# A change to a kernel

A Trainium2 kernel in raw Bass. Each change is traced through the code before it is run; then its result is given, and at the end why.

## The inputs

From the reference program:

~~~python
kernel_name = 'mk_prb_d2_jaxref_r8_40acb0'
~~~

The reference program's inputs, by name, type and shape:

~~~text
L0_attn_x: float32 [4, 512, 128]
L0_attn_W_disp: float32 [128, 256]
L0_attn_W_val: float32 [128, 128]
L0_attn_rel_pos_emb: float32 [64, 16]
L0_attn_W_strain: float32 [16, 16]
L0_attn_W_pos: float32 [16, 16]
L0_attn_W_bond: float32 [16, 1]
L0_attn_W_dmg: float32 [16, 16]
L0_attn_b_dmg: float32 [16]
L0_attn_W_dmg_out: float32 [16, 1]
L0_attn_b_dmg_out: float32 [1]
L0_attn_W_cproj: float32 [128, 128]
L0_ffn_scale: float32 [128]
L0_ffn_gate_w: float32 [16, 128]
L0_ffn_gate_b: float32 [16]
L0_ffn_mlp1_w: float32 [16, 256, 128]
L0_ffn_mlp1_b: float32 [16, 256]
L0_ffn_mlp2_w: float32 [16, 128, 128]
L0_ffn_mlp2_b: float32 [16, 128]
L1_attn_w_qkv: float32 [128, 384]
L1_attn_w_out: float32 [128, 128]
L1_ffn_rw1: float32 [128, 512]
L1_ffn_rb1: float32 [512]
L1_ffn_rw2: float32 [512, 8]
L1_ffn_rb2: float32 [8]
L1_ffn_W1: float32 [8, 128, 512]
L1_ffn_b1: float32 [8, 512]
L1_ffn_W2: float32 [8, 512, 128]
L1_ffn_b2: float32 [8, 128]
~~~

## The kernel

This version passes the check below. Parts that the changes do not touch are left out, as marked.

~~~python
from contextlib import ExitStack
import concourse.bass as bass
from concourse import mybir
F32 = mybir.dt.float32
F32R = mybir.dt.float32r
ALU = mybir.AluOpType
ACT = mybir.ActivationFunctionType
AX = mybir.AxisListType
P = 128
B, T, C = 4, 512, 128
NT = T // P
TT = B * NT
H0, BD, HS = 16, 16, 8
WIN = 64
G = 2
HG = H0 // G
PAD = WIN - 1
TP = PAD + T + 1
JQ = WIN // 4
E0, K0, I0 = 16, 4, 128
LIMIT, ALPHA = 7.0, 1.702
H1, HD = 16, 8
HQ = 4
E1, K1, FF = 8, 2, 512
FQ = FF // P
EPS = 1e-5
MASKED = -3.0e38
RING = 4
SCALE1 = float(C) ** -0.5
class Count:
    def __init__(self, sem):
        self.sem, self.n = sem, 0
    def inc(self, instruction, by=1):
        instruction.then_inc(self.sem, by)
        self.n += by
        return self.n
def chain_of(engine, count):
    def link(instruction):
        engine.wait_ge(count.sem, count.inc(instruction))
    return link
def dram_rows(tensor, offset, dims):
    return bass.AP(tensor=tensor.tensor, offset=tensor.offset + offset, ap=dims)
def build(nc, t_in, out):
    ctx = ExitStack()
    with ctx:
        def sb(name, shape, dt=F32, where=ctx):
            return where.enter_context(nc.sbuf_tensor(name, shape, dt))
        def psum(name, shape, where=ctx):
            return where.enter_context(nc.psum_tensor(name, shape, F32))
        def sem(name):
            return ctx.enter_context(nc.semaphore(name))
        ident = sb("ident", [P, P])
        ACC = sb("ACC", [P, TT, C])
        nhalf = sb("nhalf", [P, TT])
        stats = sb("stats", [P, TT, 6])
        mv = sb("mv", [P, TT, 2])
        rstd = sb("rstd", [P, TT])
        with ExitStack() as l0:
            first_layer(nc, t_in, l0, sb, psum, sem, ident, ACC, nhalf, stats, mv, rstd)
        with ExitStack() as l1:
            second_layer(nc, t_in, out, l1, sb, psum, sem, ident, ACC, nhalf, stats, mv, rstd)
# ... lines 62 to 64 left out
        last = v.max(m8[:, t, :], scores[:, t, :])
# ... lines 66 to 79 left out
    need = small[:, 1, :].unsqueeze(2).to_broadcast(full)
# ... lines 81 to 89 left out
def first_layer(nc, t_in, l0, sb, psum, sem, ident, ACC, nhalf, stats, mv, rstd):
# ... lines 91 to 93 left out
    tT = sb("tT", [P, B, T], F32, l0)
    w1T = sb("w1T", [P, E0, I0], F32, l0)
    w2T = sb("w2T", [P, E0, C], F32, l0)
    b1T = sb("b1T", [P, E0], F32, l0)
    route = sb("route", [P, TT, E0], F32, l0)
    wad = sb("wad", [P, G, 2, P], F32, l0)
    PT = sb("PT", [P, WIN], F32, l0)
    lred = sb("lred", [P, 2, 4, 32], F32, l0)
    mz = sb("mz", [P, JQ, WIN], F32, l0)
    bdmg = sb("bdmg", [P, 1], F32, l0)
    bdo = sb("bdo", [P, 1], F32, l0)
    wval = sb("wval", [P, C], F32, l0)
    wcp = sb("wcp", [P, G, C], F32, l0)
    lones = sb("lones", [P, 4, 32], F32, l0)
    AD = sb("AD", [P, 2, B, TP], F32, l0)
    attT = sb("attT", [P, G, 2, T], F32, l0)
    vp = sb("vp", [P, 8, HG, 32], F32, l0)
    Z = sb("Z", [P, JQ, T], F32, l0)
    d_x = [sem(f"d_x{b}") for b in range(B)]
    d_attn_w, d_gate_w, d_mlp_w, d_band0 = sem("d_attn_w"), sem("d_gate_w"), sem("d_mlp_w"), sem("d_band0")
    band = nc.dram_tensor("band", [2, 2, 32, 64, P], F32, kind="Internal").ap()
    with ExitStack() as su:
        X = sb("X", [P, TT, C], F32, su)
        XN = sb("XN", [P, TT, C], F32, su)
        TF = sb("TF", [P, TT, C], F32, su)
# ... lines 119 to 135 left out
        ones8 = sb("ones8", [P, HG], F32, su)
        mt = sb("mt", [WIN, WIN], F32, su)
        mt2 = sb("mt2", [WIN, JQ, 32, 4], F32, su)
        zero = sb("zero", [P, 2048], F32, su)
        ss = sb("ss", [P, TT], F32, su)
        r2 = sb("r2", [P, TT], F32, su)
        gsc = sb("gsc", [P, TT, E0], F32, su)
# ... lines 143 to 149 left out
        S = [psum(f"su{i}", [P, 512], su) for i in range(8)]
        block = su.enter_context(nc.Block())
# ... lines 152 to 161 left out
        def _(sp):
            for b in range(B):
                sp.dma_start(X[:, NT * b:NT * b + NT, :], x[:, NT * b:NT * b + NT, :]).then_inc(d_x[b], 16)
            wd = t_in["L0_attn_W_disp"]
            with nc.allow_non_contiguous_dma(reason="small weights"):
                sp.dma_start(wdisp[:], wd.rearrange("k (g n) -> k g n", g=G)).then_inc(d_attn_w, 16)
                for s, n in enumerate(("L0_attn_W_strain", "L0_attn_W_dmg")):
                    sp.dma_start(wrep[:, s, :], dram_rows(t_in[n], 0, [[0, HG], [BD, BD], [1, BD]])).then_inc(d_attn_w, 16)
                for s, n in enumerate(("L0_attn_W_bond", "L0_attn_W_dmg_out")):
                    sp.dma_start(wcol[:, s:s + 1], dram_rows(t_in[n], 0, [[0, HG], [1, BD], [1, 1]])).then_inc(d_attn_w, 16)
                sp.dma_start(bdmg[:], dram_rows(t_in["L0_attn_b_dmg"], 0, [[0, HG], [1, BD], [1, 1]])).then_inc(d_attn_w, 16)
                sp.dma_start(bdo[:], dram_rows(t_in["L0_attn_b_dmg_out"], 0, [[0, P], [1, 1]])).then_inc(d_attn_w, 16)
                sp.dma_start(rel[:], t_in["L0_attn_rel_pos_emb"]).then_inc(d_attn_w, 16)
                sp.dma_start(wpos[:], dram_rows(t_in["L0_attn_W_pos"], 0, [[BD, BD], [0, HG], [1, BD]])).then_inc(d_attn_w, 16)
                sp.dma_start(wval[:], t_in["L0_attn_W_val"]).then_inc(d_attn_w, 16)
                for half in range(2):
                    sp.dma_start(wcp[64 * half:64 * half + 64, :, :],
                                 t_in["L0_attn_W_cproj"].rearrange("(g r) n -> r g n", g=G)).then_inc(d_attn_w, 16)
                sp.dma_start(gw[:], t_in["L0_ffn_gate_w"]).then_inc(d_gate_w, 16)
                sp.dma_start(gb[:], dram_rows(t_in["L0_ffn_gate_b"], 0, [[0, P], [1, E0]])).then_inc(d_gate_w, 16)
                sp.dma_start(scl[:], dram_rows(t_in["L0_ffn_scale"], 0, [[1, P], [1, 1]])).then_inc(d_gate_w, 16)
                sp.dma_start(w1r[:], dram_rows(t_in["L0_ffn_mlp1_w"], 0, [[2 * C, I0], [2 * I0 * C, E0], [1, C]])).then_inc(d_mlp_w, 16)
                sp.dma_start(w2r[:], t_in["L0_ffn_mlp2_w"].rearrange("e h i -> h e i")).then_inc(d_mlp_w, 16)
                sp.dma_start(b1r[:], t_in["L0_ffn_mlp1_b"]).then_inc(d_mlp_w, 16)
                sp.dma_start(b2r[:], t_in["L0_ffn_mlp2_b"]).then_inc(d_mlp_w, 16)
            sp.wait_ge(zero_ready, 1)
            flat = band.rearrange("a k n r s -> (a k n r s)").rearrange("(p f) -> p f", p=P)
            for i in range(4):
                sp.dma_start(flat[:, 2048 * i:2048 * i + 2048], zero[:]).then_inc(d_band0, 16)
            sp.wait_ge(d_band0, 64)
        @block.gpsimd
        def _(pool):
            link = chain_of(pool, s_pool)
            link(pool.memset(ident[:], 0.0))
            pool.affine_select(out=ident[:], in_=ident[:], compare_op=ALU.not_equal, fill=1.0, base=0,
                               pattern=[[-1, P]], channel_multiplier=1).then_inc(const_ready, 1)
            pool.memset(nhalf[:], -0.5)
            link(pool.memset(ones8[:], 1.0))
            link(pool.affine_select(out=mask8[:], in_=ones8[:], compare_op=ALU.is_ge, fill=0.0, base=0,
                                    pattern=[[-BD, HG]], channel_multiplier=1))
            pool.affine_select(out=mask8[:], in_=mask8[:], compare_op=ALU.is_ge, fill=0.0, base=BD - 1,
                               pattern=[[BD, HG]], channel_multiplier=-1).then_inc(const_ready, 1)
            link(pool.memset(zero[:], 0.0))
            link(pool.affine_select(out=mt[:], in_=zero[0:WIN, 0:WIN], compare_op=ALU.is_ge, fill=MASKED,
                                    base=-PAD, pattern=[[1, WIN]], channel_multiplier=1))
            pool.tensor_copy(mt2[:], mt[:].rearrange("t (q j) -> t q j", j=4).unsqueeze(2).to_broadcast([WIN, JQ, 32, 4])
                             ).then_inc(mt_ready, 1)
            pool.memset(lones[:], 0.0)
            link(pool.memset(vp[:], 0.0))
            for hh in range(4):
                last = pool.memset(lones[:, hh, 8 * hh:8 * hh + 8], 1.0)
            link(last)
            pool.memset(AD[:, :, :, 0:PAD], 0.0)
            pool.memset(AD[:, :, :, PAD + T:TP], 0.0)
            pool.memset(xnT[:, :, 0:PAD], 0.0)
            pool.memset(xnT[:, :, PAD + T:TP], 0.0).then_inc(zero_ready, 1)
            pool.wait_ge(mv_ready, 1)
            link(pool.tensor_scalar(rstd[:], mv[:, :, 1], EPS, 1.0, ALU.add, ALU.mult))
            pool.tensor_tensor(rstd[:], rstd[:], nhalf[:], ALU.pow).then_inc(rstd_ready, 1)
            pool.wait_ge(ss_ready, 1)
            link(pool.tensor_scalar(r2[:], ss[:], 1.0 / C, EPS, ALU.mult, ALU.add))
            pool.tensor_tensor(r2[:], r2[:], nhalf[:], ALU.pow).then_inc(r2_ready, 1)
        @block.vector
        def _(v):
# ... lines 226 to 240 left out
            for s in range(2):
                for a in range(4):
                    last = v.tensor_scalar(lred[:, s, a, a:32:4], mask8[:], wcol[:, s:s + 1], None, ALU.mult)
            v.tensor_scalar(bdo[:], bdo[:], 0.5, None, ALU.mult).then_inc(blk_ready, 1)
            v.wait_ge(rstd_ready, 1)
            for t in range(TT):
                last = v.tensor_scalar(XN[:, t, :], X[:, t, :], mv[:, t, 0:1], rstd[:, t:t + 1], ALU.subtract, ALU.mult)
# ... lines 248 to 278 left out
        def _(act):
            for b in range(B):
                act.wait_ge(xnT_pe, b + 1)
                act.copy(xnT[:, b, PAD:PAD + T], S[2 + b][:, :]).then_inc(xnT_sb, 1)
            act.wait_ge(wt_pe, 1)
            act.copy(wdispT[:], S[6][:, 0:G * P]).then_inc(wt_sb, 1)
            act.wait_ge(wad_pe, 1)
            act.copy(wad[:], S[7][:]).then_inc(wad_sb, 1)
            act.wait_ge(d_gate_w, 48)
            for b in range(B):
                act.wait_ge(tT_pe, b + 1)
                act.activation(tT[:, b, :], S[2 + b][:, :], ACT.Copy, scale=scl[:, 0:1]).then_inc(tT_sb, 1)
            act.wait_ge(exp_ready, 1)
            act.activation(route[:], route[:], ACT.Exp).then_inc(exp_done, 1)
            for i in range(8):
                act.wait_ge(mlp_pe, i + 1)
                dst, e = (w1T, 4 * i) if i < 4 else (w2T, 4 * i - 16)
                act.activation(dst[:, e:e + 4, :].rearrange("p e c -> p (e c)"), S[6 + i % 2][:, :], ACT.Copy,
                               scale=1.0 if i < 4 else (LIMIT + 1.0) / 2).then_inc(mlp_sb, 1)
            for i in range(4):
                act.wait_ge(mzt_pe, i + 1)
                act.copy(mz[:, 4 * i:4 * i + 4, :].rearrange("p q t -> p (q t)"), S[4 + i % 2][:, 0:256]).then_inc(mzt_sb, 1)
# ... lines 301 to 368 left out
    items_reduced, banks_free = sem("items_reduced"), sem("banks_free")
    strain_ready, gelu_done, th_ready = sem("strain_ready"), sem("gelu_done"), sem("th_ready")
    w1_staged, h_ready, xg_ready, sig_ready, s_ready, y_ready, y_used = (
        sem(n) for n in ("w1_staged", "h_ready", "xg_ready", "sig_ready", "s_ready", "y_ready", "y_used"))
    ad_pe, ad_sb = sem("ad_pe"), sem("ad_sb")
    zm_ready, zt_ready, mx_ready, zs_ready, ex_ready = (sem(n) for n in ("zm_ready", "zt_ready", "mx_ready", "zs_ready", "ex_ready"))
    d_out = [sem("d_skew0"), sem("d_skew1")]
    d_in = [sem("d_band_in0"), sem("d_band_in1")]
    band_pe, band_act, band_dve, vw_pe, vw_sb, nd_pe, rc_ready, att_ready = (
        sem(n) for n in ("band_pe", "band_act", "band_dve", "vw_pe", "vw_sb", "nd_pe", "rc_ready", "att_ready"))
    cp_pe = sem("cp_pe")
    for g in range(G):
        with ExitStack() as lp:
            ring = sb(f"ring{g}", [P, RING, 2, B, T], F32, lp)
            xg = sb(f"xg{g}", [P, 2, T], F32, lp)
            t2 = sb(f"t2{g}", [P, 2, T], F32, lp)
            w1s = sb(f"w1s{g}", [P, I0], F32, lp)
            LG = psum(f"LG{g}", [P, 2, 2, T], lp)
            PH = psum(f"PH{g}", [P, 2, T], lp)
            PY = psum(f"PY{g}", [P, 2, 4, C], lp)
            block = lp.enter_context(nc.Block())
            N0 = g * WIN
            Q0 = g * JQ
            U0 = g * 32
            @block.gpsimd
            def _(pool):
                if g == 0:
                    pool.sem_inc(items_reduced, RING)
                    pool.sem_inc(banks_free, 2)
                    pool.sem_inc(y_used, 2)
                    pool.sem_inc(xg_ready, 1)
                def stage(it):
                    pool.tensor_copy(w1s[:], w1T[:, bass.ds(HG * g + it, 1), :]).then_inc(w1_staged, 1)
                stage(0)
                with pool.Fori(0, 7) as it:
                    pool.wait_ge(h_ready, U0 + 4 * it + 4)
                    stage(it + 1)
            @block.vector
            def _(v):
                for i in range(4):
                    v.wait_ge(ad_pe, 8 * g + 2 * i + 2)
                    v.tensor_copy(AD[:, i // 2, 2 * (i % 2) + 1, PAD:PAD + T], LG[:, i % 2, 1, :]).then_inc(ad_sb, 1)
                v.wait_ge(ad_sb, 8 * g + 8)
                def item(n, j):
                    slot = n % RING
                    v.wait_ge(items_reduced, N0 + j + 1)
                    for s, extra in ((0, PT[:, bass.ds(j, 1)]), (1, bdmg[:, 0:1])):
                        v.scalar_tensor_tensor(out=ring[:, slot, s, :, :], in0=AD[:, s, :, bass.ds(j, T)], scalar=extra,
                                               in1=AD[:, s, :, PAD:PAD + T], op0=ALU.add, op1=ALU.subtract
                                               ).then_inc(strain_ready, 1)
                def logits(par, q):
                    v.wait_ge(th_ready, Q0 + q + 1)
                    zq = Z[:, bass.ds(q, 1), :].rearrange("p o t -> p (o t)")
                    v.scalar_tensor_tensor(out=zq, in0=zq, scalar=-5.0, in1=LG[:, par, 0, :], op0=ALU.mult, op1=ALU.add
                                           ).then_inc(banks_free, 1)
                def glu_in(c, it, u):
                    v.wait_ge(h_ready, u + 1)
                    v.tensor_scalar(xg[:, c % 2, :], PH[:, c % 2, :], b1T[:, bass.ds(HG * g + it, 1)], LIMIT,
                                    ALU.add, ALU.min).then_inc(xg_ready, 1)
                def glu_out(c, u):
                    v.wait_ge(sig_ready, u + 1)
                    v.scalar_tensor_tensor(out=xg[:, c % 2, :], in0=t2[:, c % 2, :], scalar=1.0, in1=xg[:, c % 2, :],
                                           op0=ALU.add, op1=ALU.mult).then_inc(s_ready, 1)
                def combine(c, it, u):
                    v.wait_ge(y_ready, u + 1)
                    for i in range(4):
                        a = ACC[:, 4 * c + i, :]
                        ins = v.scalar_tensor_tensor(out=a, in0=PY[:, c % 2, i, :], scalar=route[:, 4 * c + i, bass.ds(HG * g + it, 1)],
                                                     in1=a, op0=ALU.mult, op1=ALU.add)
                    ins.then_inc(y_used, 1)
                def body(it, last=False):
                    j, u = 8 * it, U0 + 4 * it
                    glu_in(0, it, u)
                    item(2, j + 2)
                    glu_out(0, u)
                    item(3, j + 3)
                    glu_in(1, it, u + 1)
                    item(4, j + 4)
                    combine(0, it, u)
                    glu_out(1, u + 1)
                    item(5, j + 5)
                    logits(0, 2 * it)
                    glu_in(2, it, u + 2)
                    item(6, j + 6)
                    combine(1, it, u + 1)
                    glu_out(2, u + 2)
                    glu_in(3, it, u + 3)
                    item(7, j + 7)
                    combine(2, it, u + 2)
                    glu_out(3, u + 3)
                    if not last:
                        item(0, j + 8)
                        item(1, j + 9)
                    combine(3, it, u + 3)
                    logits(1, 2 * it + 1)
                item(0, 0)
                item(1, 1)
                with v.Fori(0, 7) as it:
                    body(it)
                body(7, True)
            @block.scalar
            def _(act):
                for i in range(4):
                    act.wait_ge(ad_pe, 8 * g + 2 * i + 1)
                    act.copy(AD[:, i // 2, 2 * (i % 2), PAD:PAD + T], LG[:, i % 2, 0, :]).then_inc(ad_sb, 1)
                def gelu(n, j):
                    slot = n % RING
                    act.wait_ge(strain_ready, 2 * (N0 + j) + 2)
                    act.activation(ring[:, slot], ring[:, slot], ACT.Gelu).then_inc(gelu_done, 1)
                def tanh(par, q):
                    act.wait_ge(items_reduced, RING + N0 + 4 * q + 4)
                    act.activation(Z[:, bass.ds(q, 1), :].rearrange("p o t -> p (o t)"), LG[:, par, 1, :], ACT.Tanh, bias=bdo[:, 0:1], scale=0.5).then_inc(th_ready, 1)
                def sig(c, u):
                    act.wait_ge(xg_ready, u + 2)
                    act.activation(t2[:, c % 2, :], xg[:, c % 2, :], ACT.Tanh, scale=ALPHA / 2).then_inc(sig_ready, 1)
                def body(it, last=False):
                    j, u = 8 * it, U0 + 4 * it
                    sig(0, u)
                    gelu(1, j + 1)
                    gelu(2, j + 2)
                    sig(1, u + 1)
                    gelu(3, j + 3)
                    gelu(4, j + 4)
                    tanh(0, 2 * it)
                    gelu(5, j + 5)
                    sig(2, u + 2)
                    gelu(6, j + 6)
                    sig(3, u + 3)
                    gelu(7, j + 7)
                    if not last:
                        gelu(0, j + 8)
                    tanh(1, 2 * it + 1)
                gelu(0, 0)
                with act.Fori(0, 7) as it:
                    body(it)
                body(7, True)
            @block.tensor
            def _(pe):
                for i in range(8):
                    s, b = i // 4, i % 4
                    bank = LG[:, (i // 2) % 2, i % 2, :]
                    if i >= 4:
                        pe.wait_ge(ad_sb, 8 * g + 4)
                    pe.matmul(bank, wad[:, g, s, :], xnT[:, b, PAD:PAD + T], start=True, stop=True).then_inc(ad_pe, 1)
                pe.wait_ge(ad_sb, 8 * g + 8)
                def reduce(n, j, q):
                    slot, par = n % RING, (n // 4) % 2
                    if n % 4 == 0:
                        pe.wait_ge(banks_free, Q0 + q + 1)
                    pe.wait_ge(gelu_done, N0 + j + 1)
                    for s in range(2):
                        for b in range(B):
                            mm = pe.matmul(LG[32 * b:32 * b + 32, par, s, :], lred[:, s, n % 4, :], ring[:, slot, s, b, :],
                                           start=(n % 4 == 0), stop=(n % 4 == 3))
                    mm.then_inc(items_reduced, 1)
                def hidden(c, u, staged):
                    pe.wait_ge(w1_staged, staged)
                    pe.wait_ge(xg_ready, u)
                    pe.matmul(PH[:, c % 2, :], w1s[:], tT[:, c, :], start=True, stop=True).then_inc(h_ready, 1)
                def expert_out(c, it, u):
                    pe.wait_ge(s_ready, u + 1)
                    pe.wait_ge(y_used, u + 1)
                    for i in range(4):
                        mm = pe.matmul(PY[:, c % 2, i, :], xg[:, c % 2, P * i:P * i + P], w2T[:, bass.ds(HG * g + it, 1), :].rearrange("p o c -> p (o c)"),
                                       start=True, stop=True)
                    mm.then_inc(y_ready, 1)
                def body(it, last=False):
                    j, u, w = 8 * it, U0 + 4 * it, HG * g + it + 1
                    reduce(0, j, 2 * it)
                    hidden(1, u + 1, w)
                    expert_out(0, it, u)
                    reduce(1, j + 1, 2 * it)
                    reduce(2, j + 2, 2 * it)
                    hidden(2, u + 2, w)
                    expert_out(1, it, u + 1)
                    reduce(3, j + 3, 2 * it)
                    hidden(3, u + 3, w)
                    reduce(4, j + 4, 2 * it + 1)
                    expert_out(2, it, u + 2)
                    reduce(5, j + 5, 2 * it + 1)
                    if not last:
                        hidden(0, u + 4, w + 1)
                    reduce(6, j + 6, 2 * it + 1)
                    expert_out(3, it, u + 3)
                    reduce(7, j + 7, 2 * it + 1)
                hidden(0, U0, HG * g + 1)
                with pe.Fori(0, 7) as it:
                    body(it)
                body(7, True)
        with ExitStack() as sm:
            zs = sb(f"zs{g}", [P, 2, 32, JQ, 4], F32, sm)
            wide = sb(f"wide{g}", [P, 2, 32, P], F32, sm)
            wtT = sb(f"wtT{g}", [P, 32, P], F32, sm)
            mx = sb(f"mx{g}", [P, 2, 32], F32, sm)
            rc = sb(f"rc{g}", [P, 2, P], F32, sm)
            ZT = psum(f"ZT{g}", [P, JQ, P], sm)
            W = [psum(f"W{g}{i}", [P, 4, P], sm) for i in range(4)]
# ... lines 566 to 570 left out
                    weigh(ti)
                    gather(ti - 1)
                gather(NT - 1)
            @block.sync
            def _(sp):
                for ti in range(NT):
                    m, par = M0 + ti, ti % 2
                    sp.wait_ge(ex_ready, m + 1)
                    for k in range(2):
                        dst = dram_rows(band, (par * 2 + k) * 32 * 64 * P, [[P + 1, 64], [64 * P, 32], [1, WIN]])
                        sp.dma_start(dst, zs[64 * k:64 * k + 64, par].rearrange("r n q j -> r n (q j)")).then_inc(d_out[par], 16)
                    sp.wait_ge(d_out[par], 32 * (m // 2 + 1))
                    if ti >= 2:
                        sp.wait_ge(band_pe, 8 * (m - 1))
                    for k in range(2):
                        sp.dma_start(wide[64 * k:64 * k + 64, par], band[par, k].rearrange("n r s -> r n s")).then_inc(d_in[par], 16)
            @block.vector
            def _(v):
                zh = Z[:, :, 0:WIN]
                v.tensor_tensor(zh, zh, mz[:], ALU.add).then_inc(zm_ready, 1)
                def weigh(ti):
                    m, par = M0 + ti, ti % 2
                    v.wait_ge(zt_ready, m + 1)
                    zt = ZT[:].rearrange("p q (n j) -> p n q j", j=4)
                    v.tensor_reduce(mx[:, par], zt, AX.XY, ALU.max).then_inc(mx_ready, 1)
                    v.wait_ge(mx_ready, m + 1)
                    if ti >= 2:
                        v.wait_ge(d_out[par], 32 * (m // 2))
                    v.tensor_tensor(zs[:, par], zt, mx[:, par].unsqueeze(2).unsqueeze(3).to_broadcast([P, 32, JQ, 4]),
                                    ALU.subtract).then_inc(zs_ready, 1)
                def gather(ti):
                    m = M0 + ti
                    for i in range(1, 8, 2):
                        v.wait_ge(band_pe, 8 * m + i + 1)
                        v.tensor_copy(wtT[:, 4 * i:4 * i + 4, :], W[i % 2][:]).then_inc(band_dve, 1)
                    v.wait_ge(nd_pe, m + 1)
                    v.reciprocal(rc[:], W[3][:, 0:2, :]).then_inc(rc_ready, 1)
                    v.wait_ge(rc_ready, m + 1)
                    v.tensor_tensor(attT[:, g, :, P * ti:P * ti + P], W[3][:, 2:4, :], rc[:], ALU.mult).then_inc(att_ready, 1)
                steps(weigh, gather)
            @block.scalar
            def _(act):
                def weigh(ti):
                    m, par = M0 + ti, ti % 2
                    act.wait_ge(zs_ready, m + 1)
                    act.activation(zs[:, par], zs[:, par], ACT.Exp).then_inc(ex_ready, 1)
                def gather(ti):
                    m = M0 + ti
                    act.wait_ge(vw_pe, m + 1)
                    act.wait_ge(nd_pe, m)
                    for hh in range(4):
                        ins = act.copy(vp[:, :, hh:HG:4, 8 * hh:8 * hh + 8],
                                       W[2][:].rearrange("p a c -> p (a c)").rearrange("p (n h e) -> p n h e", n=8, e=HS)[:, :, hh:HG:4, :])
                    ins.then_inc(vw_sb, 1)
                    for i in range(0, 8, 2):
                        act.wait_ge(band_pe, 8 * m + i + 1)
                        act.copy(wtT[:, 4 * i:4 * i + 4, :], W[i % 2][:]).then_inc(band_act, 1)
                steps(weigh, gather)
            @block.tensor
            def _(pe):
                def weigh(ti):
                    m = M0 + ti
                    pe.wait_ge(zs_ready, m)
                    for q in range(JQ):
                        mm = pe.transpose(ZT[:, q, :], Z[:, q, P * ti:P * ti + P], ident[:])
                    mm.then_inc(zt_ready, 1)
# ... lines 637 to 673 left out
    with ExitStack() as cp:
        O = [psum(f"O{i}", [P, 4, C], cp) for i in range(4)]
        block = cp.enter_context(nc.Block())
        @block.tensor
        def _(pe):
            for b in range(B):
                r = 64 * (b % 2)
                for i in range(NT):
                    for g in range(G):
                        mm = pe.matmul(O[b][:, i, :], attT[r:r + 64, g, b // 2, P * i:P * i + P], wcp[r:r + 64, g, :],
                                       start=(g == 0), stop=(g == G - 1))
                mm.then_inc(cp_pe, 1)
        @block.vector
        def _(v):
            for b in range(B):
                v.wait_ge(cp_pe, b + 1)
                a = ACC[:, NT * b:NT * b + NT, :]
                v.tensor_tensor(a, a, O[b][:], ALU.add)
def second_layer(nc, t_in, out, l1, sb, psum, sem, ident, ACC, nhalf, stats, mv, rstd):
# ... lines 693 to 712 left out
    with ExitStack() as su:
        wqkv = sb("wqkv", [P, 3, C], F32, su)
        XN = sb("XN2", [P, TT, C], F32, su)
# ... lines 716 to 718 left out
        HR = sb("HR", [P, FQ, B, T], F32, su)
# ... lines 720 to 727 left out
        S = [psum(f"sv{i}", [P, 512], su) for i in range(8)]
        block = su.enter_context(nc.Block())
# ... lines 730 to 736 left out
        def _(sp):
            with nc.allow_non_contiguous_dma(reason="small weights"):
                sp.dma_start(wqkv[:], t_in["L1_attn_w_qkv"].rearrange("k (s n) -> k s n", s=3)).then_inc(d_w[0], 16)
                sp.dma_start(wv[:], t_in["L1_attn_w_qkv"][:, 2 * C:3 * C]).then_inc(d_w[0], 16)
                sp.dma_start(rw1[:], t_in["L1_ffn_rw1"]).then_inc(d_w[0], 16)
                sp.dma_start(rb1r[:], t_in["L1_ffn_rb1"].rearrange("(a p) -> a p", p=P)).then_inc(d_w[0], 16)
                sp.dma_start(rw2[:], t_in["L1_ffn_rw2"].rearrange("(a p) e -> p a e", p=P)).then_inc(d_w[0], 16)
                sp.dma_start(rb2[:], dram_rows(t_in["L1_ffn_rb2"], 0, [[0, P], [1, E1]])).then_inc(d_w[0], 16)
                sp.dma_start(b1r[:], t_in["L1_ffn_b1"].rearrange("e (a p) -> (e a) p", p=P)).then_inc(d_w[0], 16)
                sp.dma_start(b2r1[:], t_in["L1_ffn_b2"]).then_inc(d_w[0], 16)
                sp.dma_start(W1[:], t_in["L1_ffn_W1"].rearrange("e k f -> k e f")).then_inc(d_w[1], 16)
                sp.dma_start(W2[:], t_in["L1_ffn_W2"].rearrange("e (a p) c -> p e a c", p=P)).then_inc(d_w[1], 16)
                sp.wait_ge(w_zero, 1)
                wout = t_in["L1_attn_w_out"].rearrange("(q h e) n -> h e q n", q=HQ, e=HD)
                for hh in range(4):
                    sp.dma_start(wo[32 * hh:32 * hh + HD, :, :], wout[hh]).then_inc(d_w[2], 16)
            sp.wait_ge(d_w[1], 32)
            sp.wait_ge(d_w[2], 64)
# ... lines 755 to 789 left out
        def _(v):
            link = chain_of(v, s_dve)
            for t in range(TT):
                last = v.bn_stats(stats[:, t, :], ACC[:, t, :])
            link(last)
            for t in range(TT):
                last = v.bn_aggr(mv[:, t, :], stats[:, t, :])
            last.then_inc(mv_ready, 1)
            v.wait_ge(rstd_ready, 1)
            for t in range(TT):
                last = v.tensor_scalar(XN[:, t, :], ACC[:, t, :], mv[:, t, 0:1], rstd[:, t:t + 1], ALU.subtract, ALU.mult)
            last.then_inc(xn_ready, 1)
            v.wait_ge(b_pe, 1)
            v.tensor_copy(b1c[:].rearrange("p e a -> p (e a)"), S[0][:, 0:E1 * FQ])
            v.tensor_copy(rb1c[:], S[0][:, 64:64 + FQ]).then_inc(b_sb, 1)
            v.wait_ge(sc_pe, 1)
            v.wait_ge(w_ready, 1)
            link(v.tensor_tensor(sc[:], S[1][:, 0:TT * E1].rearrange("p (t e) -> p t e", e=E1),
                                 rb2[:].unsqueeze(1).to_broadcast([P, TT, E1]), ALU.add))
            top_k_route(v, link, sc, gate, m8, gt, eq, c0, c1, small, E1, K1, exp_ready, exp_done).then_inc(gate_ready, 1)
            for i in range(4):
                v.wait_ge(gt_pe, i + 1)
                v.tensor_copy(gateT[:, 4 * i:4 * i + 4, :].rearrange("e t p -> e (t p)"), S[2 + i % 2][0:E1, :]).then_inc(gt_sb, 1)
            for i in range(4):
                v.wait_ge(b2_pe, i + 1)
                a = ACC[:, 4 * i:4 * i + 4, :].rearrange("p t c -> p (t c)")
                v.tensor_tensor(a, a, S[2 + i % 2][:, :], ALU.add).then_inc(b2_sb, 1)
        @block.scalar
        def _(act):
            for b in range(B):
                act.wait_ge(xT_pe, b + 1)
                act.copy(xT[:, b, :], S[2 + b][:, :]).then_inc(xT_sb, 1)
            act.wait_ge(b_sb, 1)
            for i in range(16):
                a, b = i % 4, i // 4
                act.wait_ge(hr_pe, i + 1)
                act.activation(HR[:, a, b, :], S[2 + i % 6][:, :], ACT.Relu, bias=rb1c[:, a:a + 1]).then_inc(hr_sb, 1)
            act.wait_ge(exp_ready, 1)
            act.activation(gate[:], gate[:], ACT.Exp).then_inc(exp_done, 1)
# ... lines 829 to 864 left out
    KS = sb("KS", [P, HQ, T], F32R, l1)
    QS = sb("QS", [P, HQ, T], F32R, l1)
    hi = sb("hi", [P, 2, 2, T], F32, l1)
    XB = sb("XB", [P, T], F32, l1)
    VA = sb("VA", [P, NT, H1, 32], F32, l1)
    MX = sb("MX", [P, NT, HQ, 4], F32, l1)
    NX = sb("NX", [P, NT, HQ, 4, 32], F32, l1)
    EX = sb("EX", [P, 2, 4, NT, T], F32, l1)
    ND = sb("ND", [P, 2, T], F32, l1)
    RC = sb("RC", [P, T], F32, l1)
    AT = sb("AT", [P, HQ, T], F32, l1)
    HB = sb("HB", [P, 2, FQ, T], F32, l1)
    SS = psum("SS", [P, 2, 2, T], l1)
    PHh = psum("PHh", [P, 2, T], l1)
    PYy = psum("PYy", [P, 4, C], l1)
    PN = psum("PN", [P, T], l1)
    block = l1.enter_context(nc.Block())
# ... lines 882 to 887 left out
    USES = len(tasks)
# ... lines 889 to 894 left out
    h_ready, h_relu, y_ready, y_used, d_done = (sem(n) for n in ("h_ready1", "h_relu", "y_ready1", "y_used1", "d_done"))
    UH, UE = E1 * FQ, E1
    def slot_of(name):
        return use[name] % 2
    def is_filled(b, name):
        return USES * b + use[name] + 1
    def may_fill(b, name):
        return (USES // 2) * b + use[name] // 2 + 1
    def is_emptied(b, name):
        return may_fill(b, name) + 1
# ... lines 905 to 908 left out
    def pieces(first, end):
        return [(*blocks[n // 4], n % 4) for n in range(first, end)]
    def after_scores(h):
        return 12 + 3 * h // 2, 12 + 3 * (h + 1) // 2
    @block.sync
    def _(sp):
        with sp.Fori(0, B) as b:
            sp.wait_ge(freed[slot_of("o")], is_emptied(b, "o"))
            sp.dma_start(outd[:, bass.ds(NT * b, NT), :], ACC[:, bass.ds(NT * b, NT), :]).then_inc(d_done, 16)
        sp.wait_ge(d_done, 16 * B)
    @block.gpsimd
    def _(pool):
        pool.sem_inc(freed[0], 1)
        pool.sem_inc(freed[1], 1)
        pool.sem_inc(h_relu, 2)
        pool.sem_inc(y_ready, 2)
        pool.sem_inc(y_used, 1)
        pool.sem_inc(nd_copied, 1)
        pool.sem_inc(at_ready, 2)
        pool.memset(NX[:], 0.0)
        pool.memset(VA[:], 0.0).then_inc(ms_ready, 1)
        pool.wait_ge(ms_ready, 1)
        pool.memset(VA[:, :, :, HD:HD + 1], 1.0).then_inc(ms_ready, 1)
# ... lines 932 to 1138 left out
_OUT = ((B, T, C), "float32")
def kernel(**inputs):
# ... lines 1141 to 1145 left out
    for name in inputs:
        a = np.ascontiguousarray(inputs[name])
        arrays[f"in_{name}"] = a
        handles[name] = nc.dram_tensor(f"in_{name}", a.shape, mybir.dt.from_np(a.dtype), kind="ExternalInput").ap()
    out = nc.dram_tensor("out", _OUT[0], F32, kind="ExternalOutput").ap()
# ... lines 1151 to 1153 left out
~~~

## The check

Each version is built for the chip and then run in the instruction-level simulator with its race detector on. The run must end, and the outputs must be finite and agree with the reference within bounds. A version can fail by a data race, a semaphore race, a deadlock, NaN or inf, wrong values, a read of memory that it has not written, or a refusal by the build. The simulator fills memory that was never written with NaN and refuses most reads of bytes that still belong to an earlier tile.

## Change 1, to the kernel above

~~~diff
--- before.py
+++ after.py
@@ -26,6 +26,8 @@
 EPS = 1e-5
 MASKED = -3.0e38
 RING = 4
+PE_ITEMS = (1, 4, 6)
+NPE = len(PE_ITEMS)
 SCALE1 = float(C) ** -0.5
 class Count:
     def __init__(self, sem):
@@ -105,6 +107,8 @@
     wval = sb("wval", [P, C], F32, l0)
     wcp = sb("wcp", [P, G, C], F32, l0)
     lones = sb("lones", [P, 4, 32], F32, l0)
+    DHL = sb("DHL", [P, 2, B, TP], F32R, l0)
+    eyes = sb("eyes", [P, 2, P], F32R, l0)
     AD = sb("AD", [P, 2, B, TP], F32, l0)
     attT = sb("attT", [P, G, 2, T], F32, l0)
     vp = sb("vp", [P, 8, HG, 32], F32, l0)
@@ -136,7 +140,6 @@
         ones8 = sb("ones8", [P, HG], F32, su)
         mt = sb("mt", [WIN, WIN], F32, su)
         mt2 = sb("mt2", [WIN, JQ, 32, 4], F32, su)
-        zero = sb("zero", [P, 2048], F32, su)
         ss = sb("ss", [P, TT], F32, su)
         r2 = sb("r2", [P, TT], F32, su)
         gsc = sb("gsc", [P, TT, E0], F32, su)
@@ -187,7 +190,7 @@
             sp.wait_ge(zero_ready, 1)
             flat = band.rearrange("a k n r s -> (a k n r s)").rearrange("(p f) -> p f", p=P)
             for i in range(4):
-                sp.dma_start(flat[:, 2048 * i:2048 * i + 2048], zero[:]).then_inc(d_band0, 16)
+                sp.dma_start(flat[:, 2048 * i:2048 * i + 2048], Z[:, 0:4, :].rearrange("p q t -> p (q t)")).then_inc(d_band0, 16)
             sp.wait_ge(d_band0, 64)
         @block.gpsimd
         def _(pool):
@@ -195,14 +198,15 @@
             link(pool.memset(ident[:], 0.0))
             pool.affine_select(out=ident[:], in_=ident[:], compare_op=ALU.not_equal, fill=1.0, base=0,
                                pattern=[[-1, P]], channel_multiplier=1).then_inc(const_ready, 1)
+            pool.memset(Z[:, 4:8, 0:32], 0.0)
             pool.memset(nhalf[:], -0.5)
             link(pool.memset(ones8[:], 1.0))
             link(pool.affine_select(out=mask8[:], in_=ones8[:], compare_op=ALU.is_ge, fill=0.0, base=0,
                                     pattern=[[-BD, HG]], channel_multiplier=1))
             pool.affine_select(out=mask8[:], in_=mask8[:], compare_op=ALU.is_ge, fill=0.0, base=BD - 1,
                                pattern=[[BD, HG]], channel_multiplier=-1).then_inc(const_ready, 1)
-            link(pool.memset(zero[:], 0.0))
-            link(pool.affine_select(out=mt[:], in_=zero[0:WIN, 0:WIN], compare_op=ALU.is_ge, fill=MASKED,
+            link(pool.memset(Z[:, 0:4, :], 0.0))
+            link(pool.affine_select(out=mt[:], in_=Z[0:WIN, 0, 0:WIN], compare_op=ALU.is_ge, fill=MASKED,
                                     base=-PAD, pattern=[[1, WIN]], channel_multiplier=1))
             pool.tensor_copy(mt2[:], mt[:].rearrange("t (q j) -> t q j", j=4).unsqueeze(2).to_broadcast([WIN, JQ, 32, 4])
                              ).then_inc(mt_ready, 1)
@@ -241,6 +245,8 @@
             for s in range(2):
                 for a in range(4):
                     last = v.tensor_scalar(lred[:, s, a, a:32:4], mask8[:], wcol[:, s:s + 1], None, ALU.mult)
+            v.tensor_copy(eyes[:, 0, :], ident[:])
+            v.tensor_scalar(eyes[:, 1, :], ident[:], -1.0, None, ALU.mult)
             v.tensor_scalar(bdo[:], bdo[:], 0.5, None, ALU.mult).then_inc(blk_ready, 1)
             v.wait_ge(rstd_ready, 1)
             for t in range(TT):
@@ -370,7 +376,8 @@
     strain_ready, gelu_done, th_ready = sem("strain_ready"), sem("gelu_done"), sem("th_ready")
     w1_staged, h_ready, xg_ready, sig_ready, s_ready, y_ready, y_used = (
         sem(n) for n in ("w1_staged", "h_ready", "xg_ready", "sig_ready", "s_ready", "y_ready", "y_used"))
-    ad_pe, ad_sb = sem("ad_pe"), sem("ad_sb")
+    ad_pe, ad_sb, dh_ready, dl_ready = sem("ad_pe"), sem("ad_sb"), sem("dh_ready"), sem("dl_ready")
+    sd_ready, sd_taken = sem("sd_ready"), sem("sd_taken")
     zm_ready, zt_ready, mx_ready, zs_ready, ex_ready = (sem(n) for n in ("zm_ready", "zt_ready", "mx_ready", "zs_ready", "ex_ready"))
     d_out = [sem("d_skew0"), sem("d_skew1")]
     d_in = [sem("d_band_in0"), sem("d_band_in1")]
@@ -384,18 +391,27 @@
             t2 = sb(f"t2{g}", [P, 2, T], F32, lp)
             w1s = sb(f"w1s{g}", [P, I0], F32, lp)
             LG = psum(f"LG{g}", [P, 2, 2, T], lp)
-            PH = psum(f"PH{g}", [P, 2, T], lp)
-            PY = psum(f"PY{g}", [P, 2, 4, C], lp)
+            SD = psum(f"SD{g}", [P, 2, T], lp)
+            PH = psum(f"PH{g}", [P, T], lp)
+            PY = psum(f"PY{g}", [P, 4, C], lp)
             block = lp.enter_context(nc.Block())
             N0 = g * WIN
             Q0 = g * JQ
             U0 = g * 32
+            D0 = g * 8
+            def runs(engine, body):
+                with engine.Fori(0, 3) as it:
+                    body(it, 32, 32)
+                body(3, 32, 0)
+                with engine.Fori(4, 7) as it:
+                    body(it, 0, 0)
+                body(7, 0, None)
             @block.gpsimd
             def _(pool):
                 if g == 0:
                     pool.sem_inc(items_reduced, RING)
                     pool.sem_inc(banks_free, 2)
-                    pool.sem_inc(y_used, 2)
+                    pool.sem_inc(y_used, 1)
                     pool.sem_inc(xg_ready, 1)
                 def stage(it):
                     pool.tensor_copy(w1s[:], w1T[:, bass.ds(HG * g + it, 1), :]).then_inc(w1_staged, 1)
@@ -409,21 +425,23 @@
                     v.wait_ge(ad_pe, 8 * g + 2 * i + 2)
                     v.tensor_copy(AD[:, i // 2, 2 * (i % 2) + 1, PAD:PAD + T], LG[:, i % 2, 1, :]).then_inc(ad_sb, 1)
                 v.wait_ge(ad_sb, 8 * g + 8)
-                def item(n, j):
+                def item(n, j, t0):
                     slot = n % RING
                     v.wait_ge(items_reduced, N0 + j + 1)
                     for s, extra in ((0, PT[:, bass.ds(j, 1)]), (1, bdmg[:, 0:1])):
-                        v.scalar_tensor_tensor(out=ring[:, slot, s, :, :], in0=AD[:, s, :, bass.ds(j, T)], scalar=extra,
-                                               in1=AD[:, s, :, PAD:PAD + T], op0=ALU.add, op1=ALU.subtract
-                                               ).then_inc(strain_ready, 1)
-                def logits(par, q):
+                        if s == 0 or n not in PE_ITEMS:
+                            ins = v.scalar_tensor_tensor(out=ring[:, slot, s, :, t0:T], in0=AD[:, s, :, bass.ds(j + t0, T - t0)],
+                                                         scalar=extra, in1=AD[:, s, :, PAD + t0:PAD + T],
+                                                         op0=ALU.add, op1=ALU.subtract)
+                    ins.then_inc(strain_ready, 1)
+                def logits(par, q, t0):
                     v.wait_ge(th_ready, Q0 + q + 1)
-                    zq = Z[:, bass.ds(q, 1), :].rearrange("p o t -> p (o t)")
-                    v.scalar_tensor_tensor(out=zq, in0=zq, scalar=-5.0, in1=LG[:, par, 0, :], op0=ALU.mult, op1=ALU.add
+                    zq = Z[:, bass.ds(q, 1), t0:T].rearrange("p o t -> p (o t)")
+                    v.scalar_tensor_tensor(out=zq, in0=zq, scalar=-5.0, in1=LG[:, par, 0, t0:T], op0=ALU.mult, op1=ALU.add
                                            ).then_inc(banks_free, 1)
                 def glu_in(c, it, u):
                     v.wait_ge(h_ready, u + 1)
-                    v.tensor_scalar(xg[:, c % 2, :], PH[:, c % 2, :], b1T[:, bass.ds(HG * g + it, 1)], LIMIT,
+                    v.tensor_scalar(xg[:, c % 2, :], PH[:], b1T[:, bass.ds(HG * g + it, 1)], LIMIT,
                                     ALU.add, ALU.min).then_inc(xg_ready, 1)
                 def glu_out(c, u):
                     v.wait_ge(sig_ready, u + 1)
@@ -433,75 +451,88 @@
                     v.wait_ge(y_ready, u + 1)
                     for i in range(4):
                         a = ACC[:, 4 * c + i, :]
-                        ins = v.scalar_tensor_tensor(out=a, in0=PY[:, c % 2, i, :], scalar=route[:, 4 * c + i, bass.ds(HG * g + it, 1)],
+                        ins = v.scalar_tensor_tensor(out=a, in0=PY[:, i, :], scalar=route[:, 4 * c + i, bass.ds(HG * g + it, 1)],
                                                      in1=a, op0=ALU.mult, op1=ALU.add)
                     ins.then_inc(y_used, 1)
-                def body(it, last=False):
+                def body(it, t0, t0_next):
                     j, u = 8 * it, U0 + 4 * it
                     glu_in(0, it, u)
-                    item(2, j + 2)
+                    item(2, j + 2, t0)
                     glu_out(0, u)
-                    item(3, j + 3)
+                    item(3, j + 3, t0)
                     glu_in(1, it, u + 1)
-                    item(4, j + 4)
+                    item(4, j + 4, t0)
                     combine(0, it, u)
                     glu_out(1, u + 1)
-                    item(5, j + 5)
-                    logits(0, 2 * it)
+                    item(5, j + 5, t0)
+                    logits(0, 2 * it, t0)
                     glu_in(2, it, u + 2)
-                    item(6, j + 6)
+                    item(6, j + 6, t0)
                     combine(1, it, u + 1)
                     glu_out(2, u + 2)
                     glu_in(3, it, u + 3)
-                    item(7, j + 7)
+                    item(7, j + 7, t0)
                     combine(2, it, u + 2)
                     glu_out(3, u + 3)
-                    if not last:
-                        item(0, j + 8)
-                        item(1, j + 9)
+                    if t0_next is not None:
+                        item(0, j + 8, t0_next)
+                        item(1, j + 9, t0_next)
                     combine(3, it, u + 3)
-                    logits(1, 2 * it + 1)
-                item(0, 0)
-                item(1, 1)
-                with v.Fori(0, 7) as it:
-                    body(it)
-                body(7, True)
+                    logits(1, 2 * it + 1, t0)
+                item(0, 0, 32)
+                v.wait_ge(dh_ready, g + 1)
+                v.tensor_tensor(DHL[:, 1], AD[:, 1], DHL[:, 0].bitcast(F32), ALU.subtract).then_inc(dl_ready, 1)
+                item(1, 1, 32)
+                runs(v, body)
             @block.scalar
             def _(act):
                 for i in range(4):
                     act.wait_ge(ad_pe, 8 * g + 2 * i + 1)
                     act.copy(AD[:, i // 2, 2 * (i % 2), PAD:PAD + T], LG[:, i % 2, 0, :]).then_inc(ad_sb, 1)
-                def gelu(n, j):
-                    slot = n % RING
-                    act.wait_ge(strain_ready, 2 * (N0 + j) + 2)
-                    act.activation(ring[:, slot], ring[:, slot], ACT.Gelu).then_inc(gelu_done, 1)
-                def tanh(par, q):
+                def gelu(n, it, t0):
+                    j, slot = 8 * it + n, n % RING
+                    act.wait_ge(strain_ready, N0 + j + 1)
+                    if n not in PE_ITEMS:
+                        tiles = ring[:, slot, :, :, t0:T]
+                        act.activation(tiles, tiles, ACT.Gelu).then_inc(gelu_done, 1)
+                        return
+                    f = 2 * (NPE * (D0 + it) + PE_ITEMS.index(n))
+                    act.wait_ge(sd_ready, f + 1)
+                    act.activation(ring[:, slot, 1, 0:2, t0:T], SD[:, :, t0:T], ACT.Gelu, bias=bdmg[:, 0:1]).then_inc(sd_taken, 1)
+                    tiles = ring[:, slot, 0, :, t0:T]
+                    act.activation(tiles, tiles, ACT.Gelu)
+                    act.wait_ge(sd_ready, f + 2)
+                    act.activation(ring[:, slot, 1, 2:4, t0:T], SD[:, :, t0:T], ACT.Gelu, bias=bdmg[:, 0:1]).then_inc(gelu_done, 1)
+                def tanh(par, q, t0):
                     act.wait_ge(items_reduced, RING + N0 + 4 * q + 4)
-                    act.activation(Z[:, bass.ds(q, 1), :].rearrange("p o t -> p (o t)"), LG[:, par, 1, :], ACT.Tanh, bias=bdo[:, 0:1], scale=0.5).then_inc(th_ready, 1)
+                    act.activation(Z[:, bass.ds(q, 1), t0:T].rearrange("p o t -> p (o t)"), LG[:, par, 1, t0:T], ACT.Tanh,
+                                   bias=bdo[:, 0:1], scale=0.5).then_inc(th_ready, 1)
                 def sig(c, u):
                     act.wait_ge(xg_ready, u + 2)
                     act.activation(t2[:, c % 2, :], xg[:, c % 2, :], ACT.Tanh, scale=ALPHA / 2).then_inc(sig_ready, 1)
-                def body(it, last=False):
-                    j, u = 8 * it, U0 + 4 * it
+                def body(it, t0, t0_next):
+                    u = U0 + 4 * it
                     sig(0, u)
-                    gelu(1, j + 1)
-                    gelu(2, j + 2)
+                    gelu(1, it, t0)
+                    gelu(2, it, t0)
                     sig(1, u + 1)
-                    gelu(3, j + 3)
-                    gelu(4, j + 4)
-                    tanh(0, 2 * it)
-                    gelu(5, j + 5)
+                    gelu(3, it, t0)
+                    gelu(4, it, t0)
+                    tanh(0, 2 * it, t0)
+                    gelu(5, it, t0)
                     sig(2, u + 2)
-                    gelu(6, j + 6)
+                    gelu(6, it, t0)
                     sig(3, u + 3)
-                    gelu(7, j + 7)
-                    if not last:
-                        gelu(0, j + 8)
-                    tanh(1, 2 * it + 1)
-                gelu(0, 0)
-                with act.Fori(0, 7) as it:
-                    body(it)
-                body(7, True)
+                    gelu(7, it, t0)
+                    if t0_next is not None:
+                        gelu(0, it + 1, t0_next)
+                    tanh(1, 2 * it + 1, t0)
+                act.wait_ge(ad_sb, 8 * g + 8)
+                if g:
+                    act.wait_ge(items_reduced, RING + N0)
+                act.copy(DHL[:, 0], AD[:, 1]).then_inc(dh_ready, 1)
+                gelu(0, 0, 32)
+                runs(act, body)
             @block.tensor
             def _(pe):
                 for i in range(8):
@@ -511,50 +542,69 @@
                         pe.wait_ge(ad_sb, 8 * g + 4)
                     pe.matmul(bank, wad[:, g, s, :], xnT[:, b, PAD:PAD + T], start=True, stop=True).then_inc(ad_pe, 1)
                 pe.wait_ge(ad_sb, 8 * g + 8)
-                def reduce(n, j, q):
+                def reduce(n, j, q, t0):
                     slot, par = n % RING, (n // 4) % 2
                     if n % 4 == 0:
                         pe.wait_ge(banks_free, Q0 + q + 1)
                     pe.wait_ge(gelu_done, N0 + j + 1)
                     for s in range(2):
                         for b in range(B):
-                            mm = pe.matmul(LG[32 * b:32 * b + 32, par, s, :], lred[:, s, n % 4, :], ring[:, slot, s, b, :],
+                            mm = pe.matmul(LG[32 * b:32 * b + 32, par, s, t0:T], lred[:, s, n % 4, :], ring[:, slot, s, b, t0:T],
                                            start=(n % 4 == 0), stop=(n % 4 == 3))
                     mm.then_inc(items_reduced, 1)
+                def strain(n, it, half, t0):
+                    if half:
+                        pe.wait_ge(sd_taken, NPE * (D0 + it) + PE_ITEMS.index(n) + 1)
+                    for part in range(2):
+                        for i in range(2):
+                            pe.matmul(SD[:, i, t0:T], eyes[:, 0, :], DHL[:, part, 2 * half + i, bass.ds(8 * it + n + t0, T - t0)],
+                                      start=(part == 0), stop=False)
+                    for part in range(2):
+                        for i in range(2):
+                            mm = pe.matmul(SD[:, i, t0:T], eyes[:, 1, :], DHL[:, part, 2 * half + i, PAD + t0:PAD + T],
+                                           start=False, stop=(part == 1))
+                    mm.then_inc(sd_ready, 1)
                 def hidden(c, u, staged):
                     pe.wait_ge(w1_staged, staged)
-                    pe.wait_ge(xg_ready, u)
-                    pe.matmul(PH[:, c % 2, :], w1s[:], tT[:, c, :], start=True, stop=True).then_inc(h_ready, 1)
+                    pe.wait_ge(xg_ready, u + 1)
+                    pe.matmul(PH[:], w1s[:], tT[:, c, :], start=True, stop=True).then_inc(h_ready, 1)
                 def expert_out(c, it, u):
                     pe.wait_ge(s_ready, u + 1)
                     pe.wait_ge(y_used, u + 1)
                     for i in range(4):
-                        mm = pe.matmul(PY[:, c % 2, i, :], xg[:, c % 2, P * i:P * i + P], w2T[:, bass.ds(HG * g + it, 1), :].rearrange("p o c -> p (o c)"),
+                        mm = pe.matmul(PY[:, i, :], xg[:, c % 2, P * i:P * i + P], w2T[:, bass.ds(HG * g + it, 1), :].rearrange("p o c -> p (o c)"),
                                        start=True, stop=True)
                     mm.then_inc(y_ready, 1)
-                def body(it, last=False):
+                def body(it, t0, t0_next):
                     j, u, w = 8 * it, U0 + 4 * it, HG * g + it + 1
-                    reduce(0, j, 2 * it)
+                    reduce(0, j, 2 * it, t0)
+                    strain(1, it, 1, t0)
                     hidden(1, u + 1, w)
                     expert_out(0, it, u)
-                    reduce(1, j + 1, 2 * it)
-                    reduce(2, j + 2, 2 * it)
+                    reduce(1, j + 1, 2 * it, t0)
+                    strain(4, it, 0, t0)
+                    reduce(2, j + 2, 2 * it, t0)
                     hidden(2, u + 2, w)
                     expert_out(1, it, u + 1)
-                    reduce(3, j + 3, 2 * it)
+                    reduce(3, j + 3, 2 * it, t0)
+                    strain(4, it, 1, t0)
                     hidden(3, u + 3, w)
-                    reduce(4, j + 4, 2 * it + 1)
+                    reduce(4, j + 4, 2 * it + 1, t0)
+                    strain(6, it, 0, t0)
                     expert_out(2, it, u + 2)
-                    reduce(5, j + 5, 2 * it + 1)
-                    if not last:
+                    reduce(5, j + 5, 2 * it + 1, t0)
+                    strain(6, it, 1, t0)
+                    if t0_next is not None:
                         hidden(0, u + 4, w + 1)
-                    reduce(6, j + 6, 2 * it + 1)
+                    reduce(6, j + 6, 2 * it + 1, t0)
+                    if t0_next is not None:
+                        strain(1, it + 1, 0, t0_next)
                     expert_out(3, it, u + 3)
-                    reduce(7, j + 7, 2 * it + 1)
+                    reduce(7, j + 7, 2 * it + 1, t0)
                 hidden(0, U0, HG * g + 1)
-                with pe.Fori(0, 7) as it:
-                    body(it)
-                body(7, True)
+                pe.wait_ge(dl_ready, g + 1)
+                strain(1, 0, 0, 32)
+                runs(pe, body)
         with ExitStack() as sm:
             zs = sb(f"zs{g}", [P, 2, 32, JQ, 4], F32, sm)
             wide = sb(f"wide{g}", [P, 2, 32, P], F32, sm)
~~~

### Trace

1. The hunks, in order.
 - `PE_ITEMS`, `NPE`: constants.
 - `DHL` [P,2,4,576] and `eyes` [P,2,128], both F32R, join `l0`. `zero` leaves setup.
 - The band clear and `mt` read `Z[:, 0:4]`. Pool clears that and `Z[:, 4:8, 0:32]`.
 - Vector fills `eyes`.
 - Semaphores `dh_ready`, `dl_ready`, `sd_ready`, `sd_taken` are new.
 - PSUM: `SD` takes 2 banks, `PH` and `PY` drop to one each. `y_used` is seeded with 1.
 - `runs` splits the trips 0-2, 3, 4-6, 7 with column start 32 or 0.
 - Vector: `item` increments once and skips s=1 for items 1, 4, 6. `logits` takes `t0`, and `DHL[:, 1]` is written.
 - Scalar: `gelu` reads `SD`, `tanh` takes `t0`, and `DHL[:, 0]` is copied.
 - PE: `strain` is new, `reduce` takes `t0`, and the `hidden` wait is raised by one.

2. PSUM space. `LG` is 4 banks, `SD` 2, `PH` 1 and `PY` 1, so 8 of 8. Each `SD[:, i]` is one 2 KiB bank, and each gets its own `start=(part == 0)` followed by three additions. No group clears another's bits.

3. SBUF in the item loop, bytes per partition.
 - Outer: 512+8192+64+384+128+64 = 9344.
 - Printed `l0`: 24576 (tT, w1T, w2T) + 64 + 1024 + 2048 + 256 + 1024 + 4096 + 8 + 512 + 1024 + 512 = 35144. DHL 18432, eyes 1024, AD 18432, attT 8192, vp 8192 and Z 32768 bring it to 122184.
 - Loop: ring 65536, xg 4096, t2 4096, w1s 512 = 74240.
 - Printed total: 205768. `xnT` is declared in left-out lines; its indices imply 4*576*4 = 9216, giving 214984.
 - The Trainium skill's SBUF page gives about 208 KiB (212992) after the DMA scratch and 229376 active. The sum is 1992 bytes above the first figure and below the second. The allocation setup in `kernel` is left out, so a refusal is possible but not established.

4. F32R operands. `eyes` is written by Vector as F32R, and both matmul operands of `strain` are F32R. `DHL[:, 0]` is written whole by Scalar, pads included, since Pool cleared the `AD` pads before `zero_ready`. `DHL[:, 1]` follows `dh_ready`, and PE waits on `dl_ready`. No unwritten byte is found.

5. Can `SD` be overwritten while Scalar reads? Half 1 waits `sd_taken >= NPE*(D0+it)+index+1`: 1 at it=0 for item 1, 2 for item 4, 3 for item 6. At g=1, it=7, item 6 it is 3*15+3 = 48, the last. Half 0 of item 4 follows `reduce(1)`, whose `gelu_done` wait covers item 1's last read. Half 0 of item 6 follows `reduce(4)`, and half 0 of the next item 1 follows `reduce(6)`. `sd_ready` targets are f+1 and f+2, with f=0 first and 94 last. These match two increments per item.

6. Ring slots. `item` waits `items_reduced >= N0+j+1` against a seed of 4, so slot reuse follows the reduce four items back. Scalar writes s=1 only after `strain_ready >= N0+j+1`, which carries that order. The uncounted Gelu precedes the counted one on a FIFO engine.

7. Does the single `PH` or `PY` deadlock?
 - `hidden(c)` waits for `xg_ready` u+1 in its own index, so the previous `glu_in` is over. The first wait is 1, met by the seed; at g=1 it is 33 = 1+32.
 - `expert_out(1)` waits `y_used` 2, given by `combine(0)`, which follows `item(4)`. The own wait of `item(4)` needs only `reduce(0)`, already issued.
 - Before `tanh(0)`, `gelu(4)` needs `strain(4, it, 1)`, which stands after `reduce(3)` and before `hidden(3)`. `logits(0)` then lets `glu_in(2)` run, and `hidden(3)` follows.
 - In trip 7, `None` drops `hidden(0)`, the next strain, `item(0)`, `item(1)` and `gelu(0)` together. No cycle appears.

8. Narrowed columns. For it 0 to 3, j is at most 31 and t below 32, so t+j is at most 62, below PAD. Every skipped logit is masked. `item`, `gelu`, `strain`, `reduce`, `tanh` and `logits` share the same `t0`. Trip 3 passes `t0_next` 0, so trip 4 reads full columns that were written.

9. What do the skipped columns of `Z` hold? Trips 0-3 write q 0 to 7 from column 32 only. For g=0, Pool's memsets left zero in `Z[:, 0:8, 0:32]`; the block end and the wait for `d_band0` 64 order the DMA reads. Then `v.tensor_tensor(zh, zh, mz[:], ALU.add)` gives 0 + (-3.0e38) = -3.0e38, finite.

10. For g=1 the same instruction runs again. Before the change, `tanh` and `logits` rewrote all 512 columns of each q. Now q 0-7, columns 0-31 are not rewritten, and the memsets stand only in setup. No hunk adds a second clear. The region therefore enters with -3.0e38, and the add gives -6.0e38, below the fp32 minimum of about -3.4e38. The result is -inf on every schedule. `mz` is MASKED there because `affine_select` fills where t+j-63 < 0.

11. Where does the -inf go? `pe.transpose(ZT[:, q, :], Z[...], ident[:])` carries it. The Trainium skill's TensorE page describes the transpose as `in.T @ identity` in transpose mode and does not say what an infinity does. If treated as a product, 0 times -inf is NaN. If passed through, the row maximum stays finite because j=63 is always valid; the subtraction gives -inf and Exp gives 0, which is the masked weight. The output could then be correct, though inf has arisen on the way.

12. Remaining places. `mt` reads `Z[0:WIN, 0, 0:WIN]` after a linked memset. `mt` itself still has its link before `mt2`. Scalar at g=1 waits for `items_reduced` 68, all of g=0's reductions, before overwriting `DHL`.

13. Weighing. Synchronisation and banks close. The space sum passes one stated limit narrowly but rests on left-out lines. The fault certain from printed lines is the second mask addition onto uncleared `Z`, which makes -inf at g=1. It is harmless only if the transpose passes infinities and the check looks at outputs alone. The forecast is a non-finite value on the way.

Verdict before the run: it produces NaN or inf (chance of passing: 35 in 100).

### Result

The version was refused by the build.

~~~text
AssertionError: ran out of SBUF while allocating tensor t20 (dt.float32[128, 2, 512]); need 4096B, have 2400B (base=226944, top=229344)
  line 1201, in kernel: build(nc, handles, out)
  line 61, in build: first_layer(nc, t_in, l0, sb, psum, sem, ident, ACC, nhalf, stats, mv, rstd)
  line 391, in first_layer: t2 = sb(f"t2{g}", [P, 2, T], F32, lp)
  line 49, in sb: return where.enter_context(nc.sbuf_tensor(name, shape, dt))
~~~

## Trying a fix

The message says t20, g=0's `t2`, needs 4096 bytes while 2400 lie between base 226944 and top 229344. `w1s` then needs 512, so the loop is 2208 bytes short. `DHL` (18432) and `eyes` (1024) set it off: both stay in `l0` beside the 65536-byte `ring`. At least 2208 bytes must go. `attT[:, 1]` has exactly the shape of `t2` and is idle in both item loops; g=1's `gather` first writes it, completely, in a later block. Lending it removes 4096 bytes, where halving `t2` gives only 2048. Step 10's second fault is mended too: at g=1 the columns of `Z` that are no longer rewritten receive `MASKED` twice. A lower limit before the add keeps that sum finite.

~~~diff
--- before.py
+++ after.py
@@ -389,5 +389,5 @@
             ring = sb(f"ring{g}", [P, RING, 2, B, T], F32, lp)
             xg = sb(f"xg{g}", [P, 2, T], F32, lp)
-            t2 = sb(f"t2{g}", [P, 2, T], F32, lp)
+            t2 = attT[:, 1]
             w1s = sb(f"w1s{g}", [P, I0], F32, lp)
             LG = psum(f"LG{g}", [P, 2, 2, T], lp)
@@ -638,5 +638,5 @@
             def _(v):
                 zh = Z[:, :, 0:WIN]
-                v.tensor_tensor(zh, zh, mz[:], ALU.add).then_inc(zm_ready, 1)
+                v.scalar_tensor_tensor(out=zh, in0=zh, scalar=-1.0e30, in1=mz[:], op0=ALU.max, op1=ALU.add).then_inc(zm_ready, 1)
                 def weigh(ti):
                     m, par = M0 + ti, ti % 2
~~~

After `xg` the base is 226944; `w1s` brings it to 227456, 1888 bytes below the top. The later `sm` tensors take 66816 bytes, less than the loop. Block ends separate the uses of `attT[:, 1]`, and g=0's `gather` writes only `attT[:, 0]`. Ordinary logits lie far above -1.0e30, so the limit leaves them alone, and twice-masked entries stay near -3.0e38. The remaining risk is a fault in the new F32R or semaphore code that the refusal hid. Chance of passing: 80 in 100.

The patched version passed the check.

The build now allocates everything and the check passes, so the patch cures the overflow; the patched version was not run on a chip. No part of the change is given up, but `attT[:, 1]` must now stay unused until the item loop of g=1 ends. No run tested the limit in the mask add alone, so neither its need nor harm from the -inf is proven. Skipping the already masked columns at g=1 would also serve there.

## Why change 1 failed

The deciding rule is that tensors of open scopes must together end at or below the top that the allocator names. That limit agrees, to within 32 bytes, with the Trainium skill's SBUF page (224 KiB less 16 KiB of DMA scratch) if, as is likely, base already counts the scratch.

Before the change the same loop, without the added 19456 bytes, would end at 212096 and fit. Dropping `zero` gave the loop nothing, because that tile stood in `su`, which is closed by then. The build refuses this version, so no program exists and nothing reaches a chip.

The trace in hindsight. Step 3 went wrong in its conclusion. Its sum, 214984, recounts correctly and lies 1992 above 212992, yet the step also held it against the 229376 active bytes and left it as "a refusal is possible but not established". The scratch was never taken from the larger figure. Adding 16384 to the sum gives 231368. The message implies an end of 231552, so only 184 bytes are missing, likely padding and unprinted small tiles, while top is 32 below 229376: 1992 + 184 + 32 = 2208. The printed shapes (205768) with the size that the printed indices imply for `xnT` (9216) already exceeded the usable space, and tiles not counted could only raise the sum.

Step 13 then ranked a runtime fault first, although a build refusal precedes any run. The arithmetic of steps 9 and 10 holds, but no run tried the second mask addition unmended, so whether the check would have failed on it stays open. The patched version avoids it by raising each entry to at least -1.0e30 before the add.

To carry over. When a change adds SBUF tiles, sum every open scope at its deepest point and compare with the active size less the DMA scratch. A tile removed from a scope already closed at that point gives nothing back there.
